# Two-layer graph attention: three-part layer norm with weight preparation interleaved, first sign chunks issued early, second row tile's packing spread through the first product

A Trainium2 kernel in raw Bass, reviewed for correctness before it was run.

## The reference

~~~python
import numpy as np
import jax
import jax.numpy as jnp
def _softmax(x, axis=-1):
    return jax.nn.softmax(x, axis=axis)
def _gelu(x):
    return jax.nn.gelu(x, approximate=True)
def _silu(x):
    return jax.nn.silu(x)
def _sigmoid(x):
    return jax.nn.sigmoid(x)
def _layernorm(x, axis=-1, eps=1e-5):
    m = jnp.mean(x, axis=axis, keepdims=True)
    v = jnp.var(x, axis=axis, keepdims=True)
    return (x - m) / jnp.sqrt(v + eps)
def _scatter_add(tgt, idx, src, axis=0):
    return tgt.at[idx].add(src)
def _segment_sum(src, seg, n):
    return jax.ops.segment_sum(src, seg, n)
kernel_name = 'mk_adj_preln_d2_adj_64_445e79'
def setup_inputs(seed: int = 0):
    np.random.seed(seed)
    _w = jnp.asarray
    def _rec_inputs():
        import jax
        import jax.numpy as jnp
        _gk = jax.random.key(seed)
        x = -0.006082 + 1.001 * jax.random.normal(jax.random.fold_in(_gk, 1), (8192, 64), jnp.float32)
        _w = (1.0 + jnp.arange(8192, dtype=jnp.float32)) ** -0.5
        _w = _w / _w.mean()
        _pij = jnp.clip(0.000488281 * _w[:, None] * _w[None, :], 0.0, 1.0)
        _a = jax.random.uniform(jax.random.fold_in(_gk, 2), (8192, 8192)) < _pij
        adj = _a.astype(jnp.int32)
        return x, adj
    x, adj = _rec_inputs()
    def _L0_gnn_setup():
        import jax, jax.numpy as jnp
        import numpy as np
        ALPHA = 0.2
        NEG_INF = -9000000000000000.0
        key = jax.random.key(seed)
        k1, k2, k3, k4 = jax.random.split(key, 4)
        N, F_IN, F_OUT = (1024, 64, 64)
        h = jax.random.normal(k1, (N, F_IN), dtype=jnp.float32)
        adj = jax.random.randint(k2, (N, N), 0, 2, dtype=jnp.int32)
        lim_W = 1.414 * np.sqrt(6.0 / (F_IN + F_OUT))
        W = jax.random.uniform(k3, (F_IN, F_OUT), minval=-lim_W, maxval=lim_W, dtype=jnp.float32)
        lim_a = 1.414 * np.sqrt(6.0 / (2 * F_OUT + 1))
        a = jax.random.uniform(k4, (2 * F_OUT, 1), minval=-lim_a, maxval=lim_a, dtype=jnp.float32)
        return {'h': h, 'adj': adj, 'W': W, 'a': a}
    _L0_gnn_all = _L0_gnn_setup()
    _L0_gnn_in = {k: v for k, v in _L0_gnn_all.items() if k in ('W', 'a', )}
    del _L0_gnn_all
    def _L1_gnn_setup():
        import jax, jax.numpy as jnp
        import numpy as np
        N = 8192
        F_IN = 64
        F_OUT = 64
        NEG_SLOPE = 0.01
        MASK_FILL = -1000000000000.0
        key = jax.random.key(seed)
        k1, k2, k3, k4 = jax.random.split(key, 4)
        x = jax.random.normal(k1, (N, F_IN), dtype=jnp.float32)
        adj_matrix = jax.random.randint(k2, (N, N), 0, 2, dtype=jnp.int32)
        W = jax.random.normal(k3, (F_IN, F_OUT), dtype=jnp.float32) * (1.0 / np.sqrt(F_IN))
        a = jax.random.normal(k4, (2 * F_IN, 1), dtype=jnp.float32) * (1.0 / np.sqrt(2 * F_IN))
        return {'x': x, 'adj_matrix': adj_matrix, 'W': W, 'a': a}
    _L1_gnn_all = _L1_gnn_setup()
    _L1_gnn_in = {k: v for k, v in _L1_gnn_all.items() if k in ('W', 'a', )}
    del _L1_gnn_all
    return {
        "x": x,
        "adj": adj,
        "L0_gnn_W": _L0_gnn_in["W"],
        "L0_gnn_a": _L0_gnn_in["a"],
        "L1_gnn_W": _L1_gnn_in["W"],
        "L1_gnn_a": _L1_gnn_in["a"],
    }
def reference(x, adj, L0_gnn_W, L0_gnn_a, L1_gnn_W, L1_gnn_a):
    import jax
    import jax.numpy as jnp
    def _L0_gnn_ref(h, adj, W, a):
        import jax, jax.numpy as jnp
        import numpy as np
        ALPHA = 0.2
        NEG_INF = -9000000000000000.0
        F_OUT = W.shape[1]
        Wh = h @ W
        a1, a2 = (a[:F_OUT, 0], a[F_OUT:, 0])
        e = (Wh @ a1)[:, None] + (Wh @ a2)[None, :]
        e = jax.nn.leaky_relu(e, negative_slope=ALPHA)
        scores = jnp.where(adj > 0, e, jnp.float32(NEG_INF))
        attention = jax.nn.softmax(scores, axis=1)
        h_prime = attention @ Wh
        return jax.nn.elu(h_prime)
    def _L1_gnn_ref(x, adj_matrix, W, a):
        import jax, jax.numpy as jnp
        import numpy as np
        N = 8192
        F_IN = 64
        F_OUT = 64
        NEG_SLOPE = 0.01
        MASK_FILL = -1000000000000.0
        h = x @ W
        a1 = a[:F_OUT, 0]
        a2 = a[F_OUT:, 0]
        f1 = h @ a1
        f2 = h @ a2
        e = jax.nn.leaky_relu(f1[:, None] + f2[None, :], NEG_SLOPE)
        e = jnp.where(adj_matrix > 0, e, MASK_FILL)
        attention = jax.nn.softmax(e, axis=1)
        h_prime = attention @ h
        return jax.nn.elu(h_prime)
    h = jnp.maximum(_layernorm(x, axis=-1), 0.0)
    x = x + _L0_gnn_ref(h, adj, L0_gnn_W, L0_gnn_a)
    h = jnp.maximum(_layernorm(x, axis=-1), 0.0)
    x = x + _L1_gnn_ref(h, adj, L1_gnn_W, L1_gnn_a)
    return x
_drawn_inputs = setup_inputs
def setup_inputs(seed=0):
    import zlib
    import numpy as np
    out = dict(_drawn_inputs(seed))
    spreads = {}
    factors = {}
    for name, (base, spread) in spreads.items():
        noise = np.random.default_rng([zlib.crc32(name.encode()), seed]).standard_normal(out[name].shape)
        drawn = base * np.exp(spread * noise) if base else spread * noise
        out[name] = jnp.asarray(drawn.astype(out[name].dtype))
    for name, factor in factors.items():
        out[name] = (out[name] * factor).astype(out[name].dtype)
    return out
~~~

## The kernel before

This version passed the check below.

~~~python
from contextlib import ExitStack
from math import exp
import numpy as np
import concourse.bass as bass
from concourse import mybir
P = 128
BITS = 16
WORDS = P // BITS
CHUNK_BLOCKS = 8
CHUNK = CHUNK_BLOCKS * P
ADJ_SLOTS = 8
EARLY_SLOTS = 4
MASK_SLOTS = 4
SIGN_SLOTS = 4
EPS = 1e-5
LO = 2.0 ** 11
TOP = 2.0 ** 14
SHIFT = 32.0
TINY = 2.0 ** -61
NEAR_ZERO = 2.0 ** -60
TWO_TWICE = 0x4040
ALU = mybir.AluOpType
ACT = mybir.ActivationFunctionType
AX = mybir.AxisListType
BF16 = mybir.dt.bfloat16
FP16 = mybir.dt.float16
FP8 = mybir.dt.float8e4
F32 = mybir.dt.float32
I32 = mybir.dt.int32
U16 = mybir.dt.uint16
U32 = mybir.dt.uint32
def two_layer_graph_attention(nc, x, adj, W0, a0, W1, a1, identity_in, powers_in, out):
    N, F = x.shape
    TILES = N // P
    BLOCKS = N // P
    CHUNKS = N // CHUNK
    HALF_CHUNKS = CHUNKS // 2
    HB = BLOCKS // 2
    MAIN_PER_CHUNK = BLOCKS // HALF_CHUNKS
    TW = BLOCKS * WORDS
    HW = TW // 2
    C1 = F + 1
    PARTS = (3, 2)
    COLS = [p * C1 for p in PARTS]
    NORM_PARTS = ((0, 3 * BLOCKS // 4), (3 * BLOCKS // 4, BLOCKS))
    GROUP = 4
    GROUPS = BLOCKS // GROUP
    LAYERS = ((W0, a0, 0.2), (W1, a1, 0.01))
    x1 = nc.dram_tensor("x_after_layer0", (N, F), F32).ap()
    threshold_dram = [nc.dram_tensor(f"threshold{l}", (BLOCKS, P), F32).ap() for l in range(2)]
    with ExitStack() as ctx:
        def sb(name, shape, dt):
            return ctx.enter_context(nc.sbuf_tensor(name, shape, dt))
        def ps(name, shape, dt=F32):
            return ctx.enter_context(nc.psum_tensor(name, shape, dt))
        def sem(name):
            return ctx.enter_context(nc.semaphore(name))
        packed = sb("packed_adj", [P, TILES * TW], U16)
        steep_values = sb("steep_values", [P, BLOCKS, 3, C1], BF16)
        shallow_values = sb("shallow_values", [P, BLOCKS, 2, C1], FP16)
        values = [steep_values, shallow_values]
        thresholds = sb("thresholds", [P, N], F32)
        work = sb("work", [P, 2, BLOCKS, P], FP8)
        adj_in = sb("adj_in", [P, ADJ_SLOTS, CHUNK], I32)
        mask = sb("mask", [P, MASK_SLOTS, CHUNK], FP8)
        sign = sb("sign", [P, SIGN_SLOTS, CHUNK], BF16)
        sign_words = sb("sign_words", [P, TW], U16)
        steep_words = sb("steep_words", [P, TW], U16)
        shallow_words = sign_words
        identity = sb("identity", [P, P], F32)
        powers_f = sb("powers_f", [P, WORDS], F32)
        powers = sb("powers", [P, WORDS], BF16)
        s_row = sb("s_row", [P, TILES], F32)
        scale_a = sb("scale_a", [P, TILES], F32)
        scale_c = sb("scale_c", [P, TILES], F32)
        mean_wh = sb("mean_wh", [P, F], F32)
        scale_c_lo = sb("scale_c_lo", [P, TILES], F32)
        sums = sb("sums", [P, sum(PARTS), C1], F32)
        total = sb("total", [P, C1], F32)
        e_small = sb("e_small", [P, 4], F32)
        e_mid = sb("e_mid", [P, 4, F], F32)
        x_in = sb("x_in", [P, F], F32)
        x_out = sb("x_out", [P, F], F32)
        xs = work[:].rearrange("p a b c -> p (a b c)").bitcast(F32).rearrange("p (b f) -> p b f", b=BLOCKS)
        ts = adj_in[:, 0:EARLY_SLOTS, :].rearrange("p a b -> p (a b)").bitcast(F32).rearrange("p (b f) -> p b f", b=BLOCKS)
        hs = adj_in[:, EARLY_SLOTS:, :].rearrange("p a b -> p (a b)").bitcast(F32).rearrange("p (b f) -> p b f", b=BLOCKS)
        hT = sign[:, 0:2, :].rearrange("p a b -> p (a b)").bitcast(F32).rearrange("p (s c) -> p s c", c=P)
        small = mask[:].rearrange("p a b -> p (a b)").bitcast(F32)
        cols = small[:, 0:8 * BLOCKS].rearrange("p (a b) -> p a b", a=8)
        sd = small[:, 8 * BLOCKS:10 * BLOCKS].rearrange("p (b t) -> p b t", t=2)
        wT = small[0:F, 10 * BLOCKS:10 * BLOCKS + P]
        dT = small[0:BLOCKS, 10 * BLOCKS + P:10 * BLOCKS + 2 * P]
        spare = sums[:].rearrange("p a b -> p (a b)")
        ones = spare[:, 0:P]
        wpair = spare[:, P:P + 2 * (F + 2)].rearrange("p (a b) -> p a b", a=2)
        w_twice = spare[:, P + 2 * (F + 2):P + 2 * (F + 2) + F]
        a_cols = sb("a_cols", [F, 2], F32)
        one_col = sb("one_col", [P, 8], F32)
        top = sb("top", [1, 1], F32)
        h_sums = sb("h_sums", [P, GROUPS], F32)
        h_mean = sb("h_mean", [P, 1], F32)
        mean_lhs = sb("mean_lhs", [P, P], F32)
        acc = [ps("acc_steep", [P, 512]), ps("acc_shallow", [P, 512])]
        pack = [ps(f"pack{h}", [P, 2, HW]) for h in range(2)]
        turn = [ps(f"turn{h}", [P, 512]) for h in range(2)]
        feat = [ps(f"feat{h}", [P, 512]) for h in range(2)]
        consts_in = sem("consts_in")
        params_in = sem("params_in")
        adj_loaded = [sem(f"adj_loaded{i}") for i in range(ADJ_SLOTS)]
        x_loaded = [sem(f"x_loaded{h}") for h in range(2)]
        row_squares = sem("row_squares")
        norm_done = sem("norm_done")
        h_mean_ready = sem("h_mean_ready")
        elu_step = sem("elu_step")
        norm_ready = sem("norm_ready")
        centred = sem("centred")
        squared = sem("squared")
        thr_rows_ready = sem("thr_rows_ready")
        scaled = sem("scaled")
        steep_cut = sem("steep_cut")
        shallow_cut = sem("shallow_cut")
        thr_stored = sem("thr_stored")
        thr_loaded = [sem(f"thr_loaded{h}") for h in range(2)]
        step = sem("dve_step")
        params_free = sem("params_free")
        wt_done = sem("wt_done")
        wt_ready = sem("wt_ready")
        wa_done = sem("wa_done")
        wpair_ready = sem("wpair_ready")
        var_ready = sem("var_ready")
        std_ready = sem("std_ready")
        h_ready = sem("h_ready")
        turned = sem("turned")
        hT_ready = sem("hT_ready")
        feat_done = sem("feat_done")
        feat_read = sem("feat_read")
        mean_done = sem("mean_done")
        dmax_ready = sem("dmax_ready")
        dmax_turned = sem("dmax_turned")
        top_ready = sem("top_ready")
        top_spread = sem("top_spread")
        exp_args = sem("exp_args")
        factors_ready = sem("factors_ready")
        thr_ready = sem("thr_ready")
        thr_turned = sem("thr_turned")
        dT_ready = sem("dT_ready")
        values_ready = sem("values_ready")
        mask_ready = sem("mask_ready")
        sign_ready = sem("sign_ready")
        chunk_packed = sem("chunk_packed")
        words_read = sem("words_read")
        split_step = sem("split_step")
        mat_ready = [sem("steep_ready"), sem("shallow_ready")]
        mat_used = [sem("steep_used"), sem("shallow_used")]
        sums_ready = [sem("steep_sums"), sem("shallow_sums")]
        sums_used = sem("sums_used")
        epi = sem("epilogue_step")
        neg_ready = sem("neg_ready")
        exp_ready = sem("exp_ready")
        out_ready = sem("out_ready")
        x_in_loaded = sem("x_in_loaded")
        out_stored = sem("out_stored")
        EPI_STEPS = 5
        block = ctx.enter_context(nc.Block())
        @block.sync
        def _(sp):
            sp.dma_start(identity[:], identity_in).then_inc(consts_in, 16)
            sp.dma_start(powers_f[:], powers_in).then_inc(consts_in, 16)
            def load_adj(k):
                for c in range(CHUNKS):
                    sp.wait_ge(mask_ready, CHUNKS * k + (c - ADJ_SLOTS + 1))
                    sp.dma_start(adj_in[:, c % ADJ_SLOTS, :],
                                 adj[bass.ds(k * P, P), c * CHUNK:(c + 1) * CHUNK]
                                 ).then_inc(adj_loaded[c % ADJ_SLOTS], 16)
            for l, (W, a, _) in enumerate(LAYERS):
                src = (x if l == 0 else x1).rearrange("(b p) f -> p b f", p=P)
                if l == 1:
                    sp.wait_ge(mask_ready, CHUNKS * TILES)
                for h, (b0, b1) in enumerate(NORM_PARTS):
                    if h == 1:
                        sp.wait_ge(params_free, l + 1)
                        for q in range(2):
                            sp.dma_start(w_twice[q * F:(q + 1) * F, :], W).then_inc(params_in, 16)
                            sp.dma_start(wpair[q * F:(q + 1) * F, q, 0:F], W).then_inc(params_in, 16)
                        sp.dma_start(a_cols[:], a.rearrange("(t o) u -> o (t u)", t=2),
                                     allow_slow_non_contiguous=True).then_inc(params_in, 16)
                    if l == 1:
                        sp.wait_ge(out_stored, 16 * b1)
                    sp.dma_start(ts[:, b0:b1, :], src[:, b0:b1, :]).then_inc(x_loaded[h], 16)
                sp.wait_ge(dT_ready, l + 1)
                sp.dma_start(threshold_dram[l], dT).then_inc(thr_stored, 16)
                sp.wait_ge(thr_stored, 16 * (l + 1))
                if l == 1:
                    sp.wait_ge(sign_ready, CHUNKS * TILES)
                row = threshold_dram[l].rearrange("b p -> (b p)")
                for h in range(2):
                    here = slice(h * N // 2, (h + 1) * N // 2)
                    sp.dma_start(thresholds[:, here], row[here].partition_broadcast(P)).then_inc(thr_loaded[h], 16)
                if l == 0:
                    sp.wait_ge(shallow_cut, 2)
                    for c in range(EARLY_SLOTS):
                        sp.dma_start(adj_in[:, c, :], adj[0:P, c * CHUNK:(c + 1) * CHUNK]
                                     ).then_inc(adj_loaded[c], 16)
                    sp.wait_ge(values_ready, 1)
                    for c in range(EARLY_SLOTS, CHUNKS):
                        sp.dma_start(adj_in[:, c % ADJ_SLOTS, :], adj[0:P, c * CHUNK:(c + 1) * CHUNK]
                                     ).then_inc(adj_loaded[c % ADJ_SLOTS], 16)
                    with sp.Fori(1, TILES) as k:
                        load_adj(k)
        @block.gpsimd
        def _(pool):
            for l in range(2):
                src = x if l == 0 else x1
                dst = x1 if l == 0 else out
                def rows(k, first=False):
                    if not first:
                        pool.wait_ge(out_ready, l * TILES + k)
                    pool.nop(nofuse=True)
                    pool.dma_start(x_in[:], src[bass.ds(k * P, P), :]).then_inc(x_in_loaded, 16)
                    n = l * TILES + k
                    pool.wait_ge(epi, EPI_STEPS * (n + 1))
                    pool.nop(nofuse=True)
                    nc.gpsimd.tensor_scalar(e_mid[:, 1, :], e_mid[:, 0, :], 0.0, None, ALU.min).then_inc(neg_ready, 1)
                    nc.gpsimd.tensor_scalar(e_mid[:, 3, :], e_mid[:, 0, :], 0.0, -1.0, ALU.max, ALU.add
                                            ).then_inc(elu_step, 1)
                    pool.wait_ge(elu_step, 2 * n + 1)
                    pool.wait_ge(x_in_loaded, 16 * (n + 1))
                    pool.nop(nofuse=True)
                    nc.gpsimd.tensor_tensor(e_mid[:, 3, :], e_mid[:, 3, :], x_in[:], ALU.add).then_inc(elu_step, 1)
                    pool.wait_ge(elu_step, 2 * n + 2)
                    pool.wait_ge(exp_ready, n + 1)
                    if not (l == 0 and isinstance(k, int) and k == 0):
                        pool.wait_ge(out_stored, 16 * n)
                    pool.nop(nofuse=True)
                    nc.gpsimd.tensor_tensor(x_out[:], e_mid[:, 3, :], e_mid[:, 2, :], ALU.add).then_inc(out_ready, 1)
                    pool.wait_ge(out_ready, n + 1)
                    pool.nop(nofuse=True)
                    pool.dma_start(dst[bass.ds(k * P, P), :], x_out[:]).then_inc(out_stored, 16)
                if l == 1:
                    pool.wait_ge(out_stored, 16 * TILES)
                rows(0, first=(l == 0))
                with pool.Fori(1, TILES) as k:
                    rows(k)
            pool.wait_ge(out_stored, 16 * 2 * TILES)
        @block.scalar
        def _(act):
            for l, (_, _, slope) in enumerate(LAYERS):
                for h, (b0, b1) in enumerate(NORM_PARTS):
                    act.wait_ge(centred, 2 * l + h + 1)
                    nc.scalar.activation(hs[:, b0:b1, :], ts[:, b0:b1, :], ACT.Square).then_inc(squared, 1)
                for h, (b0, b1) in enumerate(NORM_PARTS):
                    act.wait_ge(var_ready, 2 * l + h + 1)
                    nc.scalar.activation(cols[:, 1, b0:b1], cols[:, 0, b0:b1], ACT.Sqrt).then_inc(std_ready, 1)
                act.wait_ge(norm_done, l + 1)
                nc.scalar.activation(one_col[:, 4:5], acc[1][:, 2:3], ACT.Sqrt, scale=F / 2.0).then_inc(norm_ready, 1)
                for g in range(GROUPS):
                    act.wait_ge(turned, GROUPS * l + g + 1)
                    if g >= 2:
                        act.wait_ge(feat_done, GROUPS * l + g - 1)
                    nc.scalar.activation(hT[:, 2 * (g % 2):2 * (g % 2) + 2, :].rearrange("p a b -> p (a b)"),
                                         turn[g % 2][:, 0:2 * P], ACT.Copy, accum_out=h_sums[:, g:g + 1]
                                         ).then_inc(hT_ready, 1)
                act.wait_ge(exp_args, l + 1)
                d = sd[:, :, 1]
                nc.scalar.activation(cols[:, 2, :], d, ACT.Exp, bias=one_col[:, 1:2], scale=1.0)
                nc.scalar.activation(cols[:, 3, :], d, ACT.Exp, bias=one_col[:, 2:3], scale=slope)
                nc.scalar.activation(scale_a[:], cols[:, 4, :], ACT.Exp)
                nc.scalar.activation(cols[:, 5, :], cols[:, 5, :], ACT.Exp).then_inc(factors_ready, 1)
                for n, (to, src, cut) in enumerate((
                        (steep_values[:, :, 0, 0:F], hs, steep_cut), (shallow_values[:, :, 0, 0:F], ts, shallow_cut),
                        (steep_values[:, :, 1, 0:F], hs, steep_cut))):
                    act.wait_ge(scaled, 4 * l + n + 1)
                    nc.scalar.activation(to, src, ACT.Copy).then_inc(cut, 1)
                act.wait_ge(thr_rows_ready, l + 1)
                for h in range(2):
                    act.wait_ge(thr_loaded[h], 16 * (l + 1))
                def signs(k, c):
                    n = l * TILES * CHUNKS + k * CHUNKS + c
                    if not (l == 0 and isinstance(k, int) and n < SIGN_SLOTS):
                        act.wait_ge(chunk_packed, n - (SIGN_SLOTS - 1))
                    act.nop(nofuse=True)
                    nc.scalar.activation(sign[:, c % SIGN_SLOTS, :], thresholds[:, c * CHUNK:(c + 1) * CHUNK],
                                         ACT.Sign, bias=s_row[:, bass.ds(k, 1)]).then_inc(sign_ready, 1)
                def scaled_sums(k, w):
                    n = l * TILES + k
                    act.wait_ge(mat_used[w], n + 1)
                    if not (l == 0 and isinstance(k, int) and k == 0):
                        act.wait_ge(sums_used, n)
                    act.nop(nofuse=True)
                    if w == 0:
                        ins = nc.scalar.activation(sums[:, 0:3, :].rearrange("p t c -> p (t c)"), acc[0][:, 0:COLS[0]],
                                                   ACT.Copy, scale=scale_a[:, bass.ds(k, 1)])
                    else:
                        nc.scalar.activation(sums[:, 3, :], acc[1][:, 0:C1], ACT.Copy, scale=scale_c[:, bass.ds(k, 1)])
                        ins = nc.scalar.activation(sums[:, 4, :], acc[1][:, C1:2 * C1], ACT.Copy,
                                                   scale=scale_c_lo[:, bass.ds(k, 1)])
                    ins.then_inc(sums_ready[w], 1)
                def negative_exp(k):
                    act.wait_ge(neg_ready, l * TILES + k + 1)
                    nc.scalar.activation(e_mid[:, 2, :], e_mid[:, 1, :], ACT.Exp).then_inc(exp_ready, 1)
                def tile(k, first=False, next1=True, next2=True):
                    for c in range(HALF_CHUNKS, CHUNKS):
                        if next1:
                            signs(k + 1, c)
                        if c == HALF_CHUNKS and not first:
                            scaled_sums(k - 1, 1)
                        if c == CHUNKS - 2 and not first:
                            negative_exp(k - 1)
                    if next2:
                        signs(k + 2, 0)
                        signs(k + 2, 1)
                    scaled_sums(k, 0)
                    if next2:
                        for c in range(2, HALF_CHUNKS):
                            signs(k + 2, c)
                for c in range(CHUNKS):
                    signs(0, c)
                for c in range(HALF_CHUNKS):
                    signs(1, c)
                tile(0, first=True)
                with act.Fori(1, TILES - 2) as k:
                    tile(k)
                tile(TILES - 2, next2=False)
                tile(TILES - 1, next1=False, next2=False)
                scaled_sums(TILES - 1, 1)
                negative_exp(TILES - 1)
        @block.tensor
        def _(pe):
            pe.wait_ge(consts_in, 32)
            for l in range(2):
                pe.wait_ge(params_in, 16 * 5 * (l + 1))
                pe.transpose(acc[0][0:F, 0:P], w_twice, identity[:]).then_inc(wt_done, 1)
                pe.wait_ge(wt_ready, l + 1)
                pe.matmul(acc[1][:, 0:2], wT, a_cols[:], start=True, stop=True).then_inc(wa_done, 1)
                pe.wait_ge(row_squares, l + 1)
                pe.matmul(acc[1][:, 2:3], ones, one_col[:, 4:5], start=True, stop=True).then_inc(norm_done, 1)
                pe.wait_ge(wpair_ready, l + 1)
                def turn_group(g):
                    pe.wait_ge(h_ready, 2 * l + (GROUP * g >= NORM_PARTS[1][0]) + 1)
                    if g >= 2:
                        pe.wait_ge(hT_ready, GROUPS * l + g - 1)
                    for q in range(2):
                        b = GROUP * g + 2 * q
                        mm = pe.transpose(turn[g % 2][:, q * P:(q + 1) * P],
                                          hs[:, b:b + 2, :].rearrange("p b f -> p (b f)"), identity[:])
                    mm.then_inc(turned, 1)
                turn_group(0)
                for g in range(GROUPS):
                    if g + 1 < GROUPS:
                        turn_group(g + 1)
                    pe.wait_ge(hT_ready, GROUPS * l + g + 1)
                    if g >= 2:
                        pe.wait_ge(feat_read, GROUPS * l + g - 1)
                    for q in range(2):
                        w = 2 * (F + 2)
                        mm = pe.matmul(feat[g % 2][:, q * w:(q + 1) * w], hT[:, 2 * (g % 2) + q, :],
                                       wpair.rearrange("p a b -> p (a b)"), start=True, stop=True)
                    mm.then_inc(feat_done, 1)
                pe.wait_ge(dmax_ready, l + 1)
                pe.transpose(acc[0][0:1, 0:P], one_col[:, 0:1], identity[:]).then_inc(dmax_turned, 1)
                pe.wait_ge(top_ready, l + 1)
                pe.matmul(acc[0][:, 0:1], ones[0:1, :], top[:], start=True, stop=True
                          ).then_inc(top_spread, 1)
                pe.wait_ge(thr_ready, l + 1)
                pe.transpose(acc[0][0:BLOCKS, 0:P], cols[:, 7, :], identity[:]).then_inc(thr_turned, 1)
                pe.wait_ge(h_mean_ready, l + 1)
                pe.matmul(acc[1][:, 0:F], mean_lhs[:], w_twice, start=True, stop=True).then_inc(mean_done, 1)
                def pack_chunk(k, c):
                    n = l * TILES * CHUNKS + k * CHUNKS + c
                    half, first_in_half = c // HALF_CHUNKS, c % HALF_CHUNKS == 0
                    if first_in_half and not (l == 0 and isinstance(k, int) and k == 0):
                        pe.wait_ge(words_read, 2 * (l * TILES + k) + half - 1)
                    pe.wait_ge(sign_ready, n + 1)
                    if l == 0:
                        pe.wait_ge(mask_ready, n + 1)
                    pe.nop(nofuse=True)
                    for b in range(CHUNK_BLOCKS):
                        at = (c % HALF_CHUNKS) * CHUNK_BLOCKS + b
                        for kind, tiles, slots in ((0, mask, MASK_SLOTS), (1, sign, SIGN_SLOTS)):
                            if kind == 0 and l == 1:
                                continue
                            mm = pe.matmul(pack[half][:, kind, at * WORDS:(at + 1) * WORDS],
                                           tiles[:, c % slots, b * P:(b + 1) * P], powers[:],
                                           start=True, stop=True)
                    mm.then_inc(chunk_packed, 1)
                def product(k, w, packing):
                    n = l * TILES + k
                    pe.wait_ge(mat_ready[w], n + 1)
                    if not (l == 0 and isinstance(k, int) and k == 0):
                        pe.wait_ge(sums_ready[w], n)
                    pe.nop(nofuse=True)
                    for b in range(BLOCKS):
                        mm = pe.matmul(acc[w][:, 0:COLS[w]], work[:, w, b, :],
                                       values[w][:, b, :, :].rearrange("p t c -> p (t c)"),
                                       start=(b == 0), stop=(b == BLOCKS - 1))
                        if b == BLOCKS - 1:
                            mm.then_inc(mat_used[w], 1)
                        if b % MAIN_PER_CHUNK == MAIN_PER_CHUNK - 1 and packing is not None:
                            kk, c0 = packing
                            pack_chunk(kk, c0 + b // MAIN_PER_CHUNK)
                def tile(k, next1=True, next2=True):
                    product(k, 0, (k + 1, HALF_CHUNKS) if next1 else None)
                    product(k, 1, (k + 2, 0) if next2 else None)
                for c in range(CHUNKS):
                    pack_chunk(0, c)
                for c in range(HALF_CHUNKS):
                    pack_chunk(1, c)
                pe.wait_ge(values_ready, l + 1)
                pe.wait_ge(shallow_cut, 2 * (l + 1))
                tile(0)
                with pe.Fori(1, TILES - 2) as k:
                    tile(k)
                tile(TILES - 2, next2=False)
                tile(TILES - 1, next1=False, next2=False)
        @block.vector
        def _(dve):
            done = [0]
            def link(ins):
                done[0] += 1
                ins.then_inc(step, 1)
                dve.wait_ge(step, done[0])
            def per_row(col):
                return col.unsqueeze(2).to_broadcast([P, BLOCKS, F])
            for l, (_, _, slope) in enumerate(LAYERS):
                nc.vector.memset(ones, 1.0)
                nc.vector.memset(wpair, 0.0).then_inc(params_free, 1)
                def part_row(i, b0, b1):
                    return cols[:, i, b0:b1].unsqueeze(2).to_broadcast([P, b1 - b0, F])
                def centre(h):
                    b0, b1 = NORM_PARTS[h]
                    dve.wait_ge(x_loaded[h], 16 * (l + 1))
                    link(nc.vector.tensor_reduce(cols[:, 0, b0:b1], ts[:, b0:b1, :], AX.X, ALU.add))
                    link(nc.vector.tensor_scalar(cols[:, 1, b0:b1], cols[:, 0, b0:b1], 1.0 / F, None, ALU.mult))
                    nc.vector.tensor_tensor(ts[:, b0:b1, :], ts[:, b0:b1, :], part_row(1, b0, b1), ALU.subtract
                                            ).then_inc(centred, 1)
                def variance(h):
                    b0, b1 = NORM_PARTS[h]
                    dve.wait_ge(squared, 2 * l + h + 1)
                    link(nc.vector.tensor_reduce(cols[:, 2, b0:b1], hs[:, b0:b1, :], AX.X, ALU.add))
                    nc.vector.tensor_scalar(cols[:, 0, b0:b1], cols[:, 2, b0:b1], 1.0 / F, EPS, ALU.mult, ALU.add
                                            ).then_inc(var_ready, 1)
                def normalise(h):
                    b0, b1 = NORM_PARTS[h]
                    dve.wait_ge(std_ready, 2 * l + h + 1)
                    link(nc.vector.reciprocal(cols[:, 3, b0:b1], cols[:, 1, b0:b1]))
                    nc.vector.scalar_tensor_tensor(hs[:, b0:b1, :], ts[:, b0:b1, :], 0.0, part_row(3, b0, b1),
                                                   ALU.max, ALU.mult).then_inc(h_ready, 1)
                centre(0)
                centre(1)
                variance(0)
                variance(1)
                normalise(0)
                normalise(1)
                if l == 0:
                    dve.wait_ge(consts_in, 32)
                    link(nc.vector.tensor_copy(powers[:], powers_f[:]))
                dve.wait_ge(params_in, 16 * 5 * (l + 1))
                link(nc.vector.tensor_tensor(total[:, 0:F], w_twice, w_twice, ALU.mult))
                nc.vector.tensor_reduce(one_col[:, 4:5], total[:, 0:F], AX.X, ALU.add).then_inc(row_squares, 1)
                dve.wait_ge(wt_done, l + 1)
                nc.vector.tensor_copy(wT, acc[0][0:F, 0:P]).then_inc(wt_ready, 1)
                dve.wait_ge(wa_done, l + 1)
                dve.wait_ge(norm_ready, l + 1)
                for h in range(2):
                    ins = nc.vector.tensor_copy(wpair[h * F:(h + 1) * F, h, F:F + 2],
                                                acc[1][h * F:(h + 1) * F, 0:2])
                ins.then_inc(wpair_ready, 1)
                for g in range(GROUPS):
                    dve.wait_ge(feat_done, GROUPS * l + g + 1)
                    src = feat[g % 2][:, 0:GROUP * (F + 2)].rearrange("p (b c) -> p b c", b=GROUP)
                    nc.vector.tensor_copy(xs[:, GROUP * g:GROUP * (g + 1), :], src[:, :, 0:F])
                    nc.vector.tensor_copy(sd[:, GROUP * g:GROUP * (g + 1), :], src[:, :, F:F + 2]
                                          ).then_inc(feat_read, 1)
                dve.wait_ge(feat_read, GROUPS * (l + 1))
                s, d = sd[:, :, 0], sd[:, :, 1]
                nc.vector.tensor_reduce(one_col[:, 0:1], d, AX.X, ALU.max).then_inc(dmax_ready, 1)
                dve.wait_ge(norm_ready, l + 1)
                link(nc.vector.tensor_scalar(one_col[:, 3:4], one_col[:, 4:5], 1.0, None, ALU.max))
                link(nc.vector.reciprocal(one_col[:, 6:7], one_col[:, 3:4]))
                link(nc.vector.tensor_scalar(one_col[:, 7:8], one_col[:, 6:7], TOP, None, ALU.mult))
                dve.wait_ge(dmax_turned, l + 1)
                nc.vector.tensor_reduce(top[:], acc[0][0:1, 0:P], AX.X, ALU.max).then_inc(top_ready, 1)
                dve.wait_ge(top_spread, l + 1)
                link(nc.vector.tensor_scalar(one_col[:, 1:2], acc[0][:, 0:1], -1.0, SHIFT, ALU.mult, ALU.add))
                link(nc.vector.tensor_scalar(one_col[:, 2:3], acc[0][:, 0:1], -slope, None, ALU.mult))
                link(nc.vector.tensor_scalar(cols[:, 6, :], s, one_col[:, 1:2], 1.0 - slope, ALU.subtract, ALU.mult))
                nc.vector.tensor_scalar(cols[:, 4, :], cols[:, 6, :], 0.0, None, ALU.min)
                nc.vector.tensor_scalar(cols[:, 5, :], cols[:, 6, :], -1.0, 0.0, ALU.mult, ALU.min
                                        ).then_inc(exp_args, 1)
                for v, to in ((d, cols[:, 7, :]), (s, s_row[:])):
                    link(nc.vector.tensor_tensor(cols[:, 0, :], v, v, ALU.mult))
                    link(nc.vector.tensor_scalar(cols[:, 0, :], cols[:, 0, :], NEAR_ZERO ** 2, None, ALU.is_ge))
                    link(nc.vector.tensor_tensor(cols[:, 1, :], v, cols[:, 0, :], ALU.mult))
                    if v is d:
                        link(nc.vector.tensor_scalar(cols[:, 1, :].bitcast(U32), cols[:, 1, :].bitcast(U32),
                                                     1, None, ALU.bitwise_or))
                        link(nc.vector.tensor_scalar(cols[:, 0, :], cols[:, 0, :], -TINY, TINY, ALU.mult, ALU.add))
                        nc.vector.tensor_tensor(to, cols[:, 1, :], cols[:, 0, :], ALU.add).then_inc(thr_ready, 1)
                        dve.wait_ge(thr_turned, l + 1)
                        nc.vector.tensor_copy(dT, acc[0][0:BLOCKS, 0:P]).then_inc(dT_ready, 1)
                    else:
                        nc.vector.tensor_scalar(to.bitcast(U32), cols[:, 1, :].bitcast(U32), 1, 1,
                                                ALU.logical_shift_right, ALU.logical_shift_left
                                                ).then_inc(thr_rows_ready, 1)
                dve.wait_ge(factors_ready, l + 1)
                steep_f, shallow_f, rest = cols[:, 2, :], cols[:, 3, :], cols[:, 6, :]
                nc.vector.tensor_tensor(hs, xs, per_row(steep_f), ALU.mult).then_inc(scaled, 1)
                link(nc.vector.tensor_scalar(shallow_f, shallow_f, one_col[:, 7:8], None, ALU.mult))
                nc.vector.tensor_tensor(ts, xs, per_row(shallow_f), ALU.mult).then_inc(scaled, 1)
                link(nc.vector.tensor_reduce(h_mean[:], h_sums[:], AX.X, ALU.add))
                nc.vector.tensor_scalar(mean_lhs[:], ones, h_mean[:], 1.0 / N, ALU.mult, ALU.mult
                                        ).then_inc(h_mean_ready, 1)
                link(nc.vector.tensor_scalar(scale_c[:], cols[:, 5, :], one_col[:, 3:4], exp(slope * SHIFT) / TOP,
                                             ALU.mult, ALU.mult))
                nc.vector.tensor_scalar(scale_c_lo[:], scale_c[:], 1.0 / LO, None, ALU.mult)
                v = shallow_values[:, :, :, F]
                link(nc.vector.tensor_copy(v[:, :, 0], shallow_f))
                link(nc.vector.tensor_tensor(rest, shallow_f, v[:, :, 0], ALU.subtract))
                nc.vector.tensor_scalar(v[:, :, 1], rest, LO, None, ALU.mult)
                dve.wait_ge(mean_done, l + 1)
                nc.vector.tensor_copy(mean_wh[:], acc[1][:, 0:F])
                dve.wait_ge(steep_cut, 2 * l + 1)
                nc.vector.tensor_tensor(hs, hs, steep_values[:, :, 0, 0:F], ALU.subtract).then_inc(scaled, 1)
                dve.wait_ge(shallow_cut, 2 * l + 1)
                nc.vector.tensor_tensor(ts, ts, shallow_values[:, :, 0, 0:F], ALU.subtract).then_inc(scaled, 1)
                v, rest = steep_values[:, :, :, F], cols[:, 7, :]
                link(nc.vector.tensor_copy(v[:, :, 0], steep_f))
                link(nc.vector.tensor_tensor(rest, steep_f, v[:, :, 0], ALU.subtract))
                link(nc.vector.tensor_copy(v[:, :, 1], rest))
                link(nc.vector.tensor_tensor(v[:, :, 2], rest, v[:, :, 1], ALU.subtract))
                dve.wait_ge(scaled, 4 * l + 4)
                nc.vector.tensor_scalar(shallow_values[:, :, 1, 0:F], ts, LO, None, ALU.mult).then_inc(shallow_cut, 1)
                dve.wait_ge(steep_cut, 2 * l + 2)
                nc.vector.tensor_tensor(steep_values[:, :, 2, 0:F], hs, steep_values[:, :, 1, 0:F], ALU.subtract
                                        ).then_inc(values_ready, 1)
                def masks(k, *chunks):
                    if l == 1:
                        return
                    for c in chunks:
                        n = k * CHUNKS + c
                        loads = CHUNKS // ADJ_SLOTS * k + c // ADJ_SLOTS + 1
                        dve.wait_ge(adj_loaded[c % ADJ_SLOTS], 16 * loads)
                        if not (isinstance(k, int) and n < MASK_SLOTS):
                            dve.wait_ge(chunk_packed, n - (MASK_SLOTS - 1))
                        dve.nop(nofuse=True)
                        nc.vector.tensor_scalar(mask[:, c % MASK_SLOTS, :], adj_in[:, c % ADJ_SLOTS, :], 0.0, None,
                                                ALU.is_gt, saturate=False).then_inc(mask_ready, 1)
                def read_words(k, half):
                    n = l * TILES + k
                    dve.wait_ge(chunk_packed, n * CHUNKS + (half + 1) * HALF_CHUNKS)
                    if l == 0:
                        nc.vector.tensor_copy(packed[:, bass.ds(k * TW + half * HW, HW)], pack[half][:, 0, :])
                    if not (l == 0 and isinstance(k, int) and k == 0):
                        dve.wait_ge(mat_ready[1], n)
                    nc.vector.tensor_scalar(sign_words[:, half * HW:(half + 1) * HW], pack[half][:, 1, :],
                                            float(2 ** BITS - 1), 0.5, ALU.add, ALU.mult).then_inc(words_read, 1)
                def split_words(k):
                    n = l * TILES + k
                    if not (l == 0 and isinstance(k, int) and k == 0):
                        dve.wait_ge(mat_ready[0], n)
                    dve.wait_ge(words_read, 2 * n + 2)
                    here = packed[:, bass.ds(k * TW, TW)]
                    nc.vector.tensor_tensor(steep_words[:], here, sign_words[:], ALU.bitwise_and
                                            ).then_inc(split_step, 1)
                    dve.wait_ge(split_step, 2 * n + 1)
                    nc.vector.tensor_tensor(shallow_words[:], here, steep_words[:], ALU.bitwise_xor
                                            ).then_inc(split_step, 1)
                def unpack(k, w):
                    n = l * TILES + k
                    if not (l == 0 and isinstance(k, int) and k == 0):
                        dve.wait_ge(mat_used[w], n)
                    dve.wait_ge(split_step, 2 * n + 1 + w)
                    words = (steep_words, shallow_words)[w][:].rearrange("p (b g) -> p b g", b=BLOCKS)
                    to = work[:, w].bitcast(U16)
                    for b in range(BITS // 2):
                        if b <= 6:
                            shift, op = 6 - b, ALU.logical_shift_left
                        else:
                            shift, op = b - 6, ALU.logical_shift_right
                        ins = nc.vector.tensor_scalar(to[:, :, b * WORDS:(b + 1) * WORDS], words, shift,
                                                      TWO_TWICE, op, ALU.bitwise_and)
                    ins.then_inc(mat_ready[w], 1)
                def epilogue(k):
                    n = l * TILES + k
                    at = [0]
                    def then(ins):
                        at[0] += 1
                        ins.then_inc(epi, 1)
                        dve.wait_ge(epi, n * EPI_STEPS + at[0])
                    if not (l == 0 and isinstance(k, int) and k == 0):
                        dve.wait_ge(epi, n * EPI_STEPS)
                        dve.wait_ge(out_ready, n)
                    dve.wait_ge(sums_ready[0], n + 1)
                    dve.wait_ge(sums_ready[1], n + 1)
                    ins = nc.vector.tensor_reduce(total[:], sums[:].rearrange("p t c -> p c t"),
                                                  AX.X, ALU.add)
                    ins.then_inc(sums_used, 1)
                    dve.wait_ge(sums_used, n + 1)
                    den, empty, full, inv = total[:, F:F + 1], e_small[:, 0:1], e_small[:, 1:2], e_small[:, 2:3]
                    then(nc.vector.tensor_scalar(empty, den, 0.0, None, ALU.is_equal))
                    then(nc.vector.tensor_tensor(full, den, empty, ALU.add))
                    then(nc.vector.reciprocal(inv, full))
                    then(nc.vector.tensor_scalar(e_mid[:, 0, :], total[:, 0:F], inv, None, ALU.mult))
                    then(nc.vector.scalar_tensor_tensor(e_mid[:, 0, :], mean_wh[:], empty, e_mid[:, 0, :],
                                                        ALU.mult, ALU.add))
                def tile(k, first=False, next1=True, next2=True):
                    H = HALF_CHUNKS
                    if next1:
                        masks(k + 1, H, H + 1)
                    unpack(k, 1)
                    if next1:
                        read_words(k + 1, 0)
                        masks(k + 1, H + 2)
                    if not first:
                        epilogue(k - 1)
                    if next1:
                        masks(k + 1, H + 3)
                    if next2:
                        masks(k + 2, 0, 1, 2)
                    if next1:
                        read_words(k + 1, 1)
                        split_words(k + 1)
                        unpack(k + 1, 0)
                    if next2:
                        masks(k + 2, 3)
                dve.wait_ge(thr_stored, 16 * (l + 1))
                masks(0, *range(HALF_CHUNKS))
                masks(0, *range(HALF_CHUNKS, CHUNKS))
                read_words(0, 0)
                masks(1, 0, 1, 2)
                read_words(0, 1)
                split_words(0)
                unpack(0, 0)
                masks(1, 3)
                tile(0, first=True)
                with dve.Fori(1, TILES - 2) as k:
                    tile(k)
                tile(TILES - 2, next2=False)
                tile(TILES - 1, next1=False, next2=False)
                epilogue(TILES - 1)
                dve.wait_ge(out_ready, TILES * (l + 1))
_INS = ["x", "adj", "L0_gnn_W", "L0_gnn_a", "L1_gnn_W", "L1_gnn_a"]
def kernel(**inputs):
    import concourse.bacc as _bacc
    from concourse import mybir as _mybir
    from concourse.bass_utils import run_bass_kernel_spmd as _run
    nc = _bacc.Bacc("TRN2", target_bir_lowering=False, num_devices=1)
    given = {name: np.ascontiguousarray(inputs[name]) for name in _INS}
    rows = np.arange(P)
    given["identity"] = np.eye(P, dtype=np.float32)
    given["powers"] = np.where((rows[:, None] % BITS) // 2 == np.arange(WORDS)[None, :],
                               2.0 ** (8 * (rows[:, None] % 2) + rows[:, None] // BITS), 0.0).astype(np.float32)
    arrays, args = {}, []
    for name, a in given.items():
        arrays[f"in_{name}"] = a
        args.append(nc.dram_tensor(f"in_{name}", a.shape, _mybir.dt.from_np(a.dtype), kind="ExternalInput").ap())
    n, f = given["x"].shape
    args.append(nc.dram_tensor("out_x", (n, f), _mybir.dt.float32, kind="ExternalOutput").ap())
    two_layer_graph_attention(nc, *args)
    r = _run(nc, [arrays], core_ids=[0])
    return r.results[0]["out_x"]
~~~

## The change

The change shortens the start of each layer. The layer norm is cut into three parts of 16, 32 and 16 blocks, so the weight work runs between parts and the last part is normalised while the first feature groups are already in flight. The row-norm matmul moves to the `feat[0]` bank, which frees the copy of the attention vectors from waiting for it. ScalarE computes two sign chunks before its last value copy, and TensorE packs all eight chunks of row tile 1 inside the first steep product instead of packing four of them before it.

~~~diff
--- before.py
+++ after.py
@@ -11,8 +11,9 @@
 ADJ_SLOTS = 8
 EARLY_SLOTS = 4
 MASK_SLOTS = 4
 SIGN_SLOTS = 4
+EARLY_SIGNS = 2
 EPS = 1e-5
 LO = 2.0 ** 11
 TOP = 2.0 ** 14
 SHIFT = 32.0
@@ -35,15 +36,15 @@
     BLOCKS = N // P
     CHUNKS = N // CHUNK
     HALF_CHUNKS = CHUNKS // 2
     HB = BLOCKS // 2
-    MAIN_PER_CHUNK = BLOCKS // HALF_CHUNKS
     TW = BLOCKS * WORDS
     HW = TW // 2
     C1 = F + 1
     PARTS = (3, 2)
     COLS = [p * C1 for p in PARTS]
-    NORM_PARTS = ((0, 3 * BLOCKS // 4), (3 * BLOCKS // 4, BLOCKS))
+    NORM_PARTS = ((0, BLOCKS // 4), (BLOCKS // 4, 3 * BLOCKS // 4), (3 * BLOCKS // 4, BLOCKS))
+    LAST = len(NORM_PARTS) - 1
     GROUP = 4
     GROUPS = BLOCKS // GROUP
     LAYERS = ((W0, a0, 0.2), (W1, a1, 0.01))
     x1 = nc.dram_tensor("x_after_layer0", (N, F), F32).ap()
@@ -106,9 +107,9 @@
         feat = [ps(f"feat{h}", [P, 512]) for h in range(2)]
         consts_in = sem("consts_in")
         params_in = sem("params_in")
         adj_loaded = [sem(f"adj_loaded{i}") for i in range(ADJ_SLOTS)]
-        x_loaded = [sem(f"x_loaded{h}") for h in range(2)]
+        x_loaded = [sem(f"x_loaded{h}") for h in range(len(NORM_PARTS))]
         row_squares = sem("row_squares")
         norm_done = sem("norm_done")
         h_mean_ready = sem("h_mean_ready")
         elu_step = sem("elu_step")
@@ -176,9 +177,9 @@
                 src = (x if l == 0 else x1).rearrange("(b p) f -> p b f", p=P)
                 if l == 1:
                     sp.wait_ge(mask_ready, CHUNKS * TILES)
                 for h, (b0, b1) in enumerate(NORM_PARTS):
-                    if h == 1:
+                    if h == LAST:
                         sp.wait_ge(params_free, l + 1)
                         for q in range(2):
                             sp.dma_start(w_twice[q * F:(q + 1) * F, :], W).then_inc(params_in, 16)
                             sp.dma_start(wpair[q * F:(q + 1) * F, q, 0:F], W).then_inc(params_in, 16)
@@ -245,15 +246,15 @@
         @block.scalar
         def _(act):
             for l, (_, _, slope) in enumerate(LAYERS):
                 for h, (b0, b1) in enumerate(NORM_PARTS):
-                    act.wait_ge(centred, 2 * l + h + 1)
+                    act.wait_ge(centred, len(NORM_PARTS) * l + h + 1)
                     nc.scalar.activation(hs[:, b0:b1, :], ts[:, b0:b1, :], ACT.Square).then_inc(squared, 1)
+                act.wait_ge(norm_done, l + 1)
+                nc.scalar.activation(one_col[:, 4:5], feat[0][:, 0:1], ACT.Sqrt, scale=F / 2.0).then_inc(norm_ready, 1)
                 for h, (b0, b1) in enumerate(NORM_PARTS):
-                    act.wait_ge(var_ready, 2 * l + h + 1)
+                    act.wait_ge(var_ready, len(NORM_PARTS) * l + h + 1)
                     nc.scalar.activation(cols[:, 1, b0:b1], cols[:, 0, b0:b1], ACT.Sqrt).then_inc(std_ready, 1)
-                act.wait_ge(norm_done, l + 1)
-                nc.scalar.activation(one_col[:, 4:5], acc[1][:, 2:3], ACT.Sqrt, scale=F / 2.0).then_inc(norm_ready, 1)
                 for g in range(GROUPS):
                     act.wait_ge(turned, GROUPS * l + g + 1)
                     if g >= 2:
                         act.wait_ge(feat_done, GROUPS * l + g - 1)
@@ -265,23 +266,26 @@
                 nc.scalar.activation(cols[:, 2, :], d, ACT.Exp, bias=one_col[:, 1:2], scale=1.0)
                 nc.scalar.activation(cols[:, 3, :], d, ACT.Exp, bias=one_col[:, 2:3], scale=slope)
                 nc.scalar.activation(scale_a[:], cols[:, 4, :], ACT.Exp)
                 nc.scalar.activation(cols[:, 5, :], cols[:, 5, :], ACT.Exp).then_inc(factors_ready, 1)
-                for n, (to, src, cut) in enumerate((
-                        (steep_values[:, :, 0, 0:F], hs, steep_cut), (shallow_values[:, :, 0, 0:F], ts, shallow_cut),
-                        (steep_values[:, :, 1, 0:F], hs, steep_cut))):
-                    act.wait_ge(scaled, 4 * l + n + 1)
-                    nc.scalar.activation(to, src, ACT.Copy).then_inc(cut, 1)
-                act.wait_ge(thr_rows_ready, l + 1)
-                for h in range(2):
-                    act.wait_ge(thr_loaded[h], 16 * (l + 1))
                 def signs(k, c):
                     n = l * TILES * CHUNKS + k * CHUNKS + c
                     if not (l == 0 and isinstance(k, int) and n < SIGN_SLOTS):
                         act.wait_ge(chunk_packed, n - (SIGN_SLOTS - 1))
                     act.nop(nofuse=True)
                     nc.scalar.activation(sign[:, c % SIGN_SLOTS, :], thresholds[:, c * CHUNK:(c + 1) * CHUNK],
                                          ACT.Sign, bias=s_row[:, bass.ds(k, 1)]).then_inc(sign_ready, 1)
+                for n, (to, src, cut) in enumerate((
+                        (steep_values[:, :, 0, 0:F], hs, steep_cut), (shallow_values[:, :, 0, 0:F], ts, shallow_cut),
+                        (steep_values[:, :, 1, 0:F], hs, steep_cut))):
+                    act.wait_ge(scaled, 4 * l + n + 1)
+                    nc.scalar.activation(to, src, ACT.Copy).then_inc(cut, 1)
+                    if n == 1:
+                        act.wait_ge(thr_rows_ready, l + 1)
+                        act.wait_ge(thr_loaded[0], 16 * (l + 1))
+                        for c in range(EARLY_SIGNS):
+                            signs(0, c)
+                act.wait_ge(thr_loaded[1], 16 * (l + 1))
                 def scaled_sums(k, w):
                     n = l * TILES + k
                     act.wait_ge(mat_used[w], n + 1)
                     if not (l == 0 and isinstance(k, int) and k == 0):
@@ -312,9 +316,9 @@
                     scaled_sums(k, 0)
                     if next2:
                         for c in range(2, HALF_CHUNKS):
                             signs(k + 2, c)
-                for c in range(CHUNKS):
+                for c in range(EARLY_SIGNS, CHUNKS):
                     signs(0, c)
                 for c in range(HALF_CHUNKS):
                     signs(1, c)
                 tile(0, first=True)
@@ -332,12 +336,14 @@
                 pe.transpose(acc[0][0:F, 0:P], w_twice, identity[:]).then_inc(wt_done, 1)
                 pe.wait_ge(wt_ready, l + 1)
                 pe.matmul(acc[1][:, 0:2], wT, a_cols[:], start=True, stop=True).then_inc(wa_done, 1)
                 pe.wait_ge(row_squares, l + 1)
-                pe.matmul(acc[1][:, 2:3], ones, one_col[:, 4:5], start=True, stop=True).then_inc(norm_done, 1)
+                pe.matmul(feat[0][:, 0:1], ones, one_col[:, 4:5], start=True, stop=True).then_inc(norm_done, 1)
                 pe.wait_ge(wpair_ready, l + 1)
+                pe.wait_ge(norm_ready, l + 1)
                 def turn_group(g):
-                    pe.wait_ge(h_ready, 2 * l + (GROUP * g >= NORM_PARTS[1][0]) + 1)
+                    part = [GROUP * g < b1 for _, b1 in NORM_PARTS].index(True)
+                    pe.wait_ge(h_ready, len(NORM_PARTS) * l + part + 1)
                     if g >= 2:
                         pe.wait_ge(hT_ready, GROUPS * l + g - 1)
                     for q in range(2):
                         b = GROUP * g + 2 * q
@@ -394,21 +400,23 @@
                                        values[w][:, b, :, :].rearrange("p t c -> p (t c)"),
                                        start=(b == 0), stop=(b == BLOCKS - 1))
                         if b == BLOCKS - 1:
                             mm.then_inc(mat_used[w], 1)
-                        if b % MAIN_PER_CHUNK == MAIN_PER_CHUNK - 1 and packing is not None:
-                            kk, c0 = packing
-                            pack_chunk(kk, c0 + b // MAIN_PER_CHUNK)
+                        share = BLOCKS // len(packing) if packing else 0
+                        if packing and b % share == share - 1:
+                            pack_chunk(*packing[b // share])
+                def chunks(k, c0, c1):
+                    return [(k, c) for c in range(c0, c1)]
+                H = HALF_CHUNKS
                 def tile(k, next1=True, next2=True):
-                    product(k, 0, (k + 1, HALF_CHUNKS) if next1 else None)
-                    product(k, 1, (k + 2, 0) if next2 else None)
+                    product(k, 0, chunks(k + 1, H, CHUNKS) if next1 else [])
+                    product(k, 1, chunks(k + 2, 0, H) if next2 else [])
                 for c in range(CHUNKS):
                     pack_chunk(0, c)
-                for c in range(HALF_CHUNKS):
-                    pack_chunk(1, c)
                 pe.wait_ge(values_ready, l + 1)
                 pe.wait_ge(shallow_cut, 2 * (l + 1))
-                tile(0)
+                product(0, 0, chunks(1, 0, CHUNKS))
+                product(0, 1, chunks(2, 0, H))
                 with pe.Fori(1, TILES - 2) as k:
                     tile(k)
                 tile(TILES - 2, next2=False)
                 tile(TILES - 1, next1=False, next2=False)
@@ -434,24 +442,20 @@
                     nc.vector.tensor_tensor(ts[:, b0:b1, :], ts[:, b0:b1, :], part_row(1, b0, b1), ALU.subtract
                                             ).then_inc(centred, 1)
                 def variance(h):
                     b0, b1 = NORM_PARTS[h]
-                    dve.wait_ge(squared, 2 * l + h + 1)
+                    dve.wait_ge(squared, len(NORM_PARTS) * l + h + 1)
                     link(nc.vector.tensor_reduce(cols[:, 2, b0:b1], hs[:, b0:b1, :], AX.X, ALU.add))
                     nc.vector.tensor_scalar(cols[:, 0, b0:b1], cols[:, 2, b0:b1], 1.0 / F, EPS, ALU.mult, ALU.add
                                             ).then_inc(var_ready, 1)
                 def normalise(h):
                     b0, b1 = NORM_PARTS[h]
-                    dve.wait_ge(std_ready, 2 * l + h + 1)
+                    dve.wait_ge(std_ready, len(NORM_PARTS) * l + h + 1)
                     link(nc.vector.reciprocal(cols[:, 3, b0:b1], cols[:, 1, b0:b1]))
                     nc.vector.scalar_tensor_tensor(hs[:, b0:b1, :], ts[:, b0:b1, :], 0.0, part_row(3, b0, b1),
                                                    ALU.max, ALU.mult).then_inc(h_ready, 1)
                 centre(0)
                 centre(1)
-                variance(0)
-                variance(1)
-                normalise(0)
-                normalise(1)
                 if l == 0:
                     dve.wait_ge(consts_in, 32)
                     link(nc.vector.tensor_copy(powers[:], powers_f[:]))
                 dve.wait_ge(params_in, 16 * 5 * (l + 1))
@@ -459,14 +463,21 @@
                 nc.vector.tensor_reduce(one_col[:, 4:5], total[:, 0:F], AX.X, ALU.add).then_inc(row_squares, 1)
                 dve.wait_ge(wt_done, l + 1)
                 nc.vector.tensor_copy(wT, acc[0][0:F, 0:P]).then_inc(wt_ready, 1)
                 dve.wait_ge(wa_done, l + 1)
-                dve.wait_ge(norm_ready, l + 1)
                 for h in range(2):
                     ins = nc.vector.tensor_copy(wpair[h * F:(h + 1) * F, h, F:F + 2],
                                                 acc[1][h * F:(h + 1) * F, 0:2])
                 ins.then_inc(wpair_ready, 1)
+                variance(0)
+                centre(2)
+                variance(1)
+                variance(2)
+                normalise(0)
+                normalise(1)
                 for g in range(GROUPS):
+                    if g == 2:
+                        normalise(2)
                     dve.wait_ge(feat_done, GROUPS * l + g + 1)
                     src = feat[g % 2][:, 0:GROUP * (F + 2)].rearrange("p (b c) -> p b c", b=GROUP)
                     nc.vector.tensor_copy(xs[:, GROUP * g:GROUP * (g + 1), :], src[:, :, 0:F])
                     nc.vector.tensor_copy(sd[:, GROUP * g:GROUP * (g + 1), :], src[:, :, F:F + 2]
~~~

## The check

The check is the build for the chip, then a run in the instruction-level simulator with its race detector on. The run must end, and the outputs must be finite and agree with the reference within bounds. The ways it can end:

A. it passes
B. a data race: two accesses to the same memory (SBUF, PSUM or DRAM) that nothing orders, a PSUM bank conflict among them
C. a semaphore race: a wait that different increments can meet, or an increment or clear that is not ordered with a wait and can change what the wait sees
D. deadlock or hang: instructions wait on each other for ever, whether the build finds the cycle, the simulator stops, or the run times out
E. NaN or inf turns up in an output or on the way
F. wrong values: finite, but they differ from the reference by more than the check allows
G. a read of memory that was never written or still holds another tile's data, or an access out of bounds
H. the build refuses the kernel: no space, an operand or instruction that the hardware rules do not allow, or a check of the builder such as low-precision accumulation
I. the chip stops the program with an error

## The review, before the run

Sizes: 64 row tiles, 64 blocks, 8 chunks per tile, `HALF_CHUNKS` 4. Norm parts are (0,16), (16,48), (48,64).

**Norm semaphores.** `centred`, `squared`, `var_ready`, `std_ready` and `h_ready` each get three increments per layer, and every wait uses `len(NORM_PARTS) * l + h + 1`. `x_loaded` has three semaphores, each waited at `16 * (l + 1)`. In `turn_group`, `part` is 0 for groups 0–3, 1 for 4–11 and 2 for 12–15, matching the boundaries.

**Cycle through the new norm order.**
- ScalarE squares all three parts, then waits `norm_done`, then takes the variance roots.
- The third square needs `centre(2)`, which VectorE runs after `variance(0)`. That needs only the first square.
- `norm_done` needs `row_squares` and the wT/wa exchange, all ahead of `variance(0)` on VectorE.
- VectorE no longer waits `norm_ready` there, so no loop closes.
- SP issues the parameters after x parts 0 and 1; VectorE waits `params_in` after `centre(1)`. The orders agree.
- `normalise(2)` at `g == 2` needs only `std_ready`. TensorE does not need part 2 before group 12.

**Bank `feat[0]`.** TensorE writes column 0, ScalarE reads it after `norm_done`, and `pe.wait_ge(norm_ready, l + 1)` precedes any feature matmul. Layer 0's VectorE reads of the bank finish at `feat_read`, before layer 1's `row_squares`. VectorE's read of `acc[1][..., 0:2]` no longer shares a bank with the norm matmul, so dropping its wait is sound. The later `norm_ready` wait before reading `one_col[:, 4:5]` remains.

**`cols`, `ts`, `hs`.** ScalarE overwrites `cols[:, 1]` only after all three centres. `normalise(2)` writes hs blocks 48–63 while TensorE reads lower blocks. The later scaling of `hs` and `ts` follows all `feat_done` counts.

**Early signs.** These deserve the least trust, because `hT` lies over sign slot 0.
- ScalarE has by then waited `scaled >= 4l+2`, which VectorE raises after every `feat_done`, so the `hT` reads are finished.
- Chunks 0 and 1 read thresholds columns 0–2047, inside the half covered by `thr_loaded[0]`. `s_row` is covered by `thr_rows_ready`.
- In layer 1 the slot waits are `chunk_packed >= 509` and `510`, already met.
- SP overwrites thresholds only after `sign_ready >= 512`, and layer 1 signs cannot run before that load.
- Of ScalarE's copies, VectorE's third `scaled` needs only the first steep copy, and VectorE raises `thr_rows_ready` and `dT_ready` before its first `scaled`, so ScalarE's pause for thresholds cannot close a cycle.
- Later signs start at `EARLY_SIGNS`, after `thr_loaded[1]`, so each chunk is issued once.

**Packing in the first product.** `share` is 64 // 8 = 8 for `product(0, 0, ...)` and 16 elsewhere, so chunk order is unchanged.
- `product(0,0)` needs `mat_ready[0]` 1. VectorE reaches `unpack(0, 0)` with `chunk_packed` 8, all from tile 0.
- `masks(1,3)` waits 8.
- `masks(1,4)` and the sign for (1,4) wait 9, which chunk (1,0) gives after block 7.
- `read_words(1,0)` waits 12, from (1,3), and `mat_ready[1]` 1, from the preceding `unpack(0,1)`.
- Chunk (1,6) needs mask 15, which VectorE writes after that read.
- `read_words(1,1)` waits 16, and `unpack(1,0)` waits `mat_used[0]` 1. Both arrive at block 63.
- Pack-bank reuse is guarded by `words_read` 1 for (1,0), 2 for (1,4) and 3 for (2,0).
- Layer 1 repeats this at offset 512 without masks. Its (1,4) sign waits 521, available inside the product.

**Moved value waits.** `values_ready` and `shallow_cut` now precede tile 1's packing. VectorE raises both before its first mask, so neither depends on that packing.

**Other points.** x1 parts wait `out_stored` at 16·16, 16·48 and 16·64, with one store in flight at a time. No use of `MAIN_PER_CHUNK` remains. The eight PSUM banks are unchanged, one semaphore is added, and the arithmetic is the same.

No suspicion stays open.

Chances: A 90, B 3, C 1.5, D 2.5, E 0.5, F 1, G 0.5, H 0.8, I 0.2.

Forecast: A

## The result

The version passed the check.

## Which parts matter

Each of these was run through the same check:

- the change without its part at lines 249 to 284 (from `act.wait_ge(centred, 2 * l + h + 1)`) of the kernel before: read memory that it had not written, or went out of bounds ("RuntimeError: Attempt to read data for psum tensor acc_shallow (id: 2) accessed memory that's uninitialized")
- the change without its part at lines 316 to 339 (from `for c in range(CHUNKS):`) of the kernel before: failed with a data race ("PsumBankConflict: PSUM bank conflict (core 0): DVE READ(acc_shallow) and the earlier PE WRITE(acc_shallow) both use PSUM bank 1, partitions 0-31, and nothing orders them: the earlier instruction is PE instruction #3 and engine DVE is only synchronized with PE instructions through #2. Two engines may not access one 2048-byte PSUM bank within the same 32-partition quadrant at the same time, reads included and whether or not their bytes overlap (here partitions 0-127 on PE and 0-63 on DVE): the bank is one single-ported RAM per partition and the hardware do")

## Why

The change holds because three edits on three engines fit together, and the two left-out runs show what happens when one engine is left behind.

**The norm matmul's bank.** TensorE now writes `feat[0][:, 0:1]` in place of `acc[1][:, 2:3]`, and ScalarE reads the new place. VectorE copies `acc[1][h * F:(h + 1) * F, 0:2]` after `wa_done` and no longer waits for `norm_ready` there.
- The run without lines 316 to 339 keeps the old norm matmul on TensorE. The norm matmul then writes `acc_shallow` after the `wa_done` matmul. VectorE is ordered only with the matmul before it, and the tool names PE instruction #3 against #2, with 0-63 partitions on VectorE. That is the first `wpair` copy. The columns differ, but the bank is one, so it is a conflict.
- The run without lines 249 to 284 keeps the old norm root on ScalarE. It still reads `acc[1][:, 2:3]`, which nothing has written by that point in layer 0, and the tool reports uninitialised `acc_shallow`.

So the dropped VectorE wait is safe only because the bank moved, and writer and reader had to move together.

**Why the wait had to go.** On VectorE, the `wpair` copies stand before `variance(0)` and `centre(2)`. On ScalarE, the norm root stands after all three squares, and the third square waits for the third `centred`, raised by `centre(2)`. Had VectorE kept its `norm_ready` wait before the copies, it would wait for ScalarE while ScalarE waited for a later VectorE instruction. This follows from the code; not run.

**Reuse of `feat[0]`.** `norm_done` precedes ScalarE's read. `pe.wait_ge(norm_ready, l + 1)` precedes the groups, and each feature matmul also waits for an `hT_ready` that ScalarE raises after its norm root. In layer 1, VectorE has passed `dve.wait_ge(feat_read, GROUPS * (l + 1))` for layer 0 long before it raises `row_squares` again. Whether the added TensorE wait is needed on its own is not run.

**Early signs.** `hT` uses four strips of 128 fp32, the bytes of sign slot 0. ScalarE reaches `signs(0, 0)` after `scaled` reached `4 * l + 2`, which VectorE raises after every `feat_done`. The two chunks read columns 0 to 2047, inside the 4096 covered by `thr_loaded[0]`. SP issues that load before it waits on any later copy, so ScalarE's pause closes no cycle. The later loop starts at `EARLY_SIGNS`, so layer 0 raises `sign_ready` 512 times. Starting at zero would give 514 and shift every later wait. The second left-out run had that loop too, but stopped at the bank conflict, so it says nothing about it.

**Packing inside the first product.** `share` is 64 // 8 = 8. `product(0, 0)` needs `mat_ready[0]` at 1, which VectorE raises before `masks(1, 3)` from tile 0's words alone. The mask and sign for chunk (1,4) wait for `chunk_packed` 9, given by chunk (1,0) after block 7. `read_words(1, 0)` waits for 12 and `read_words(1, 1)` for 16, both inside the product. The `values_ready` wait that moved ahead of this packing depends only on work before VectorE's first mask.

**Norm counts.** Five semaphores get three increments per layer, and every wait now uses `len(NORM_PARTS) * l`. A leftover `2 * l` would ask for too little in layer 1 and let readers run early; not run in isolation.

Neither left-out run reaches the early signs or the packing, so those rest on the pass and on the counts. No timing is shown.

## On a chip

No chip run is shown. A pass with the race detector bears on the PSUM collisions that the Trainium skill's page "PSUM — Partial Sum Buffer" says the hardware neither arbitrates nor stalls, but it does not replace a run. The accuracy of the `Sqrt` and `Exp` tables on silicon also stays open: the page "ScalarE: Activation LUTs" describes them as piecewise-cubic approximations built to error budgets and calls the `Sqrt` budget loose, and nothing shown says whether the simulator reproduces them.

## The review in hindsight

The forecast was right. The deciding step was "VectorE's read of `acc[1][..., 0:2]` no longer shares a bank with the norm matmul, so dropping its wait is sound." The run without lines 316 to 339 confirms it from the other side: with the norm matmul back in that bank, the same VectorE read is the reported conflict.

The review also checked the writer and reader of `feat[0]` together, which is where the other left-out run broke. Its counts for the norm parts, the early signs and the first product agree with the code.

It gave the early signs the least trust, while both left-out runs stopped at the norm matmul's bank. That is no error: both runs stop before the signs and so do not test them. Its line "VectorE no longer waits `norm_ready` there, so no loop closes." points at the cycle that the wait would have closed with the new order of `centre(2)`. It did not add that this is why the bank move and the reorder belong together.

## What to carry to other kernels

When a wait is removed because a result moved to another PSUM bank, check the writer, the reader and the engine that lost the wait as one unit. The runs here broke when either the writer or the reader stayed behind. Compare accesses by bank and 32-partition quadrant, not by column: disjoint columns of one bank and quadrant still conflict when nothing orders the two engines.
